# A change to a kernel

A Trainium2 kernel in raw Bass. Each change is traced through the code before it is run; then its result is given, and at the end why.

## The inputs

From the reference program:

~~~python
kernel_name = 'mk_adaln_d1_jaxref_r4_f00bca'
_drawn_inputs = setup_inputs
def setup_inputs(seed: int=0):
    np.random.seed(seed)
    _w = jnp.asarray
    def _L0_attn_setup():
        import jax, jax.numpy as jnp
        import numpy as np
        EPS = 1e-08
        def _combine(c1, c2):
            a1, b1 = c1
            a2, b2 = c2
            return (a1 * a2, a2 * b1 + b2)
        key = jax.random.key(seed)
        ks = jax.random.split(key, 5)
        B, S, D = (4, 512, 256)
        H = 2 * D
        x = jax.random.normal(ks[0], (B, S, D), dtype=jnp.float32)
        rms_scale = jnp.ones((D,), dtype=jnp.float32)
        split_scale = jax.random.uniform(ks[1], (D,), dtype=jnp.float32)
        W_K = jax.random.normal(ks[2], (D, H), dtype=jnp.float32) * D ** (-0.5)
        W_ugg = jax.random.normal(ks[3], (D, 3 * H), dtype=jnp.float32) * D ** (-0.5)
        W_out = jax.random.normal(ks[4], (H, D), dtype=jnp.float32) * H ** (-0.5)
        return {'x': x, 'rms_scale': rms_scale, 'split_scale': split_scale, 'W_K': W_K, 'W_ugg': W_ugg, 'W_out': W_out}
    _L0_attn_in = _L0_attn_setup()
    def _L0_ffn_setup():
        import jax, jax.numpy as jnp
        import numpy as np
        N_EMBED = 256
        FFN_HIDDEN = 1024
        NUM_EXPERTS = 8
        TOP_K = 2
        key = jax.random.key(seed)
        ks = jax.random.split(key, 8)
        d, f, E = (N_EMBED, FFN_HIDDEN, NUM_EXPERTS)
        s_d = 1.0 / np.sqrt(d)
        s_f = 1.0 / np.sqrt(f)
        return {'x': jax.random.normal(ks[0], (2, 512, d), dtype=jnp.float32), 'Wg': jax.random.uniform(ks[1], (d, E), jnp.float32, -s_d, s_d), 'bg': jax.random.uniform(ks[2], (E,), jnp.float32, -s_d, s_d), 'W1': jax.random.uniform(ks[3], (E, d, f), jnp.float32, -s_d, s_d), 'b1': jax.random.uniform(ks[4], (E, f), jnp.float32, -s_d, s_d), 'W2': jax.random.uniform(ks[5], (E, f, d), jnp.float32, -s_f, s_f), 'b2': jax.random.uniform(ks[6], (E, d), jnp.float32, -s_f, s_f)}
    _L0_ffn_in = _L0_ffn_setup()
    _L0_c = _w((lambda *s: np.random.randn(*s).astype(np.float32) * 0.05)(4, 256))
    _L0_wmod = _w((lambda *s: np.random.randn(*s).astype(np.float32) * 0.05)(256, 6 * 256) * 256 ** (-0.5))
    _d = {'L0_attn_x': _L0_attn_in['x'], 'L0_attn_rms_scale': _L0_attn_in['rms_scale'], 'L0_attn_split_scale': _L0_attn_in['split_scale'], 'L0_attn_W_K': _L0_attn_in['W_K'], 'L0_attn_W_ugg': _L0_attn_in['W_ugg'], 'L0_attn_W_out': _L0_attn_in['W_out'], 'L0_ffn_Wg': _L0_ffn_in['Wg'], 'L0_ffn_bg': _L0_ffn_in['bg'], 'L0_ffn_W1': _L0_ffn_in['W1'], 'L0_ffn_b1': _L0_ffn_in['b1'], 'L0_ffn_W2': _L0_ffn_in['W2'], 'L0_ffn_b2': _L0_ffn_in['b2'], 'L0_c': _L0_c, 'L0_wmod': _L0_wmod}
    _x0 = _d['L0_attn_x']
    _d['L0_attn_x'] = jax.random.normal(jax.random.fold_in(jax.random.key(seed), 1), (4, 1024, 256), dtype=_x0.dtype)
    del _x0
    return _d
def setup_inputs(seed=0):
    import zlib
    import numpy as np
    out = dict(_drawn_inputs(seed))
    spreads = {'L0_attn_rms_scale': (1.0, 0.6)}
    factors = {'L0_attn_split_scale': 4.433,
     'L0_attn_W_K': 8.0,
     'L0_ffn_bg': 8.0,
     'L0_ffn_b1': 25.42,
     'L0_ffn_b2': 8.0}
    for name, (base, spread) in spreads.items():
        noise = np.random.default_rng([zlib.crc32(name.encode()), seed]).standard_normal(out[name].shape)
        drawn = base * np.exp(spread * noise) if base else spread * noise
        out[name] = jnp.asarray(drawn.astype(out[name].dtype))
    for name, factor in factors.items():
        out[name] = (out[name] * factor).astype(out[name].dtype)
    return out
~~~

## The kernel

This version passes the check below. Parts that the changes do not touch are left out, as marked.

~~~python
from contextlib import ExitStack
import concourse.bass as bass
from concourse import mybir
F32 = mybir.dt.float32
F32R = mybir.dt.float32r
BF16 = mybir.dt.bfloat16
I32 = mybir.dt.int32
ALU = mybir.AluOpType
ACT = mybir.ActivationFunctionType
AX = mybir.AxisListType.X
D = 256
H = 512
E = 8
# ... lines 14 to 16 left out
TE = 256
MW = 8
DW = D + MW
NG = 8
NB = 4
TOK = NG * T
CAP = TOK
MAGIC = 0x5F3759DF
# ... lines 25 to 31 stand in the diff
KINDS = (("k_ready", 0), ("in_gated", 2), ("scanned", 1), ("o_gated", 3))
X_LOADED = ("x_loaded0", "x_loaded1", "x_loaded2")
SEMAPHORES = (
# ... lines 35 to 38 left out
    "x_stats", "x_scaled", "h_ready", "h_squared", "rms_ready", "xn_ready", "xn_turned", "xn_high", "xn_low",
# ... lines 40 to 46 stand in the diff
    "y_ready", "y_sent0", "y_sent1", "dve_a", "dve_b", "dve_c", "dve_d", "act_own", "pool_own",
)
def build(nc, x, rms, split, W_K, W_ugg, W_out, Wg, bg, W1, b1, W2, b2, c, wmod, out):
    x_rows = x.rearrange("b s d -> (b s) d")
    out_rows = out.rearrange("b s d -> (b s) d")
    Xd = nc.dram_tensor("disp_x", (ZERO + 256, DW), F32, kind="Internal").ap()
# ... lines 53 to 56 left out
    with ExitStack() as ctx:
        def sb(stack, name, shape, dt=F32):
            return stack.enter_context(nc.sbuf_tensor(name, shape, dt))
# ... lines 60 to 92 left out
        pos = sb(ctx, "pos", [128, 2, 4 * NG], I32)
# ... lines 94 to 98 left out
        prei = sb(ctx, "prei", [128, 2, E], I32)
        nf = sb(ctx, "nf", [128, 2, E])
# ... lines 101 to 107 stand in the diff
        kf = sb(ctx, "kf", [128, E])
        kf3 = sb(ctx, "kf3", [128, 4])
        nmint = sb(ctx, "nmint", [128, E], I32)
        tp = [ctx.enter_context(nc.psum_tensor(f"tp{i}", [128, 512], F32)) for i in range(2)]
        mm = [ctx.enter_context(nc.psum_tensor(f"mm{i}", [128, 512], F32)) for i in range(4)]
        yb = [ctx.enter_context(nc.psum_tensor(f"yb{i}", [128, 512], F32)) for i in range(2)]
# ... lines 114 to 131 left out
        with ExitStack() as p2:
# ... lines 133 to 140 left out
            tokb = sb(p2, "tokb", [128, 2], I32)
            wsl = sb(p2, "wsl", [128, 3, 2, 2])
            wB = sb(p2, "wB", [128, 2])
            nom = sb(p2, "nom", [128, 2])
            gbr = sb(p2, "gbr", [128, 2, D])
            fh = sb(p2, "fh", [128, 2, TE], F32R)
            fl = sb(p2, "fl", [128, 2, TE], F32R)
# ... lines 148 to 155 stand in the diff
        b2b = x2f.rearrange("p (e d) -> p e d", e=E)
# ... lines 157 to 167 left out
        nom0 = iof[:, 178:180]
        p32 = iof[:, 196:204].rearrange("p (h i) -> p h i", h=2)
        dump = iof[:, 180:196].rearrange("p (j e) -> p j e", j=2)
        S = {name: ctx.enter_context(nc.semaphore("s_" + name)) for name in SEMAPHORES}
        own = {"dve_a": 0, "dve_b": 0, "dve_c": 0, "dve_d": 0, "act_own": 0, "pool_own": 0}
        def past(e, name, n):
            if n > 0:
                e.wait_ge(S[name], n)
        def bc(ap, j):
            return ap.unsqueeze(1).to_broadcast([128, j, ap.shape[-1]])
        def link(e, ins, name):
            own[name] += 1
            ins.then_inc(S[name], 1)
            e.wait_ge(S[name], own[name])
        def lk(e, ins, name):
            own[name] += 1
            n = own[name]
            ins.then_inc(S[name], 1)
            yield
            e.wait_ge(S[name], n)
# ... lines 188 to 201 left out
        totals, early_totals = yb[1][:, 64:72], tp[0][:, 160:168]
# ... lines 203 to 211 left out
        def split_low(e, n, q):
# ... lines 213 to 222 stand in the diff
                e.reg_load(rs[h], kpk[0:1, h:h + 1])
            return rs
        def count_of(e, rs, n):
            k, half = (e.alloc_register(f"{name}{n}") for name in ("tiles", "half"))
# ... lines 227 to 231 left out
        def more_tiles(e, rs, n, tile):
            k, half = count_of(e, rs, n)
            with e.Fori(0, k):
                tile(None, 2)
            with e.If_ne(half, 0):
                tile(None, 1)
        def counter(e, engine, names):
            rl = {k: e.alloc_register(f"{engine}_{k}") for k in names}
            for r in rl.values():
                e.reg_mov(r, 0)
            def due(name, by):
                e.reg_add(rl[name], rl[name], by)
                e.wait_ge(S[name], rl[name])
                if engine in ("pool", "sp"):
                    e.sem_inc(S["tick_" + engine], 1)
            return rl, due
        def pads_put(e, n):
            for j in range(2):
                e.indirect_dma_start(out=Xm, out_offset=bass.IndirectOffsetOnAxis(ap=prei[:, j, n:n + 1], axis=0),
                                     in_=prem[:, j, :], in_offset=None).then_inc(S["pads_sent1" if n else "pads_sent0"], 16)
        def sp_program(e):
            def load_w1(n):
                raw = wraw[n % 2]
                e.dma_start(raw[:, 0:2048].rearrange("p (c n) -> p c n", c=2),
                            W1[n].rearrange("(c p) n -> p c n", p=128)).then_inc(S[f"raw_loaded{n % 2}"], 16)
# ... lines 257 to 291 left out
            def store_x2(g):
                e.wait_ge(S["x2_ready"], g + 1)
                e.dma_start(rows(out_rows, g), x2b[:, g % 2, :, :]).then_inc(S[f"x2_stored{g % 2}"], 16)
# ... lines 295 to 303 left out
            e.wait_ge(S["sent0"], SENT_EARLY)
            load_w1(1)
            load_w2(1)
            def load_b2(n0, n1):
                e.dma_start(b2b[:, n0:n1, :].rearrange("p e d -> p (e d)"),
                            b2[n0:n1, :].rearrange("e d -> (e d)").partition_broadcast(128)).then_inc(S["b2_loaded1" if n0 else "b2_loaded0"], 16)
            r_pos, r_at, r_last = (e.alloc_register("sp_" + k) for k in ("pos", "at", "last"))
            rl, due = counter(e, "sp", ("rows_turned", "meta_copied"))
            def load(rows_of):
                due("rows_turned", 2)
                due("meta_copied", 2)
                for j in range(2):
                    e.dma_start(xin[:, j, :], rows_of(j)).then_inc(S["rows_loaded"], 16)
            r_zero = e.alloc_register("sp_zero")
            e.wait_ge(S["early_places"], 1)
            e.reg_load(r_zero, earlyint[0:1, 2:3])
            e.wait_ge(S["rest_zeroed"], 32)
# ... lines 321 to 379 stand in the diff
        def pool_program(e):
# ... lines 381 to 392 left out
            e.iota(zfill[:, D + 4:D + 5].bitcast(I32), [[0, 1]], base=0, channel_multiplier=1).then_inc(S["zero_made"], 1)
# ... lines 394 to 402 left out
            for i in range(E // 2):
                e.memset(p32[:, :, i], float(32 ** i)).then_inc(S["iota_made"], 1)
# ... lines 405 to 408 left out
            e.iota(prem[:, :, 4].bitcast(I32), [[128, 2]], base=0, channel_multiplier=1).then_inc(S["meta_made"], 1)
# ... lines 410 to 454 left out
            def ln2_modulate(g):
                b = g // 2
                e.wait_ge(S["x2_scaled"], g + 1)
# ... lines 458 to 462 left out
            def send(g, half):
                name = "sent0" if g < 5 else "sent1"
                e.wait_ge(S["places_ready"], g + 1)
                e.wait_ge(S["weights_ready"], g + 1)
# ... lines 467 to 473 stand in the diff
                if g == 0:
# ... lines 475 to 493 left out
                if g == 2:
                    e.wait_ge(S["pad_places"], 1)
# ... lines 496 to 499 left out
            rl, due = counter(e, "pool", ("y_ready", "meta_copied", "y_sent0", "y_sent1", "gb_loaded"))
            def gather():
                due("meta_copied", 2)
                for j in range(2):
# ... lines 504 to 512 stand in the diff
                if parts == 1:
                    gather()
                if not first:
                    due("y_sent0", 0)
                    due("y_sent1", 0)
                add(0)
                if parts == 2:
                    due("y_ready", 1)
                    gather()
                    due("y_sent0", 16)
                    add(1)
# ... lines 524 to 540 stand in the diff
            gather()
            e.wait_ge(S["x2_stored0"], 16 * (NG // 2))
            e.wait_ge(S["x2_stored1"], 16 * (NG // 2))
            for q in range(6, 8):
# ... lines 545 to 558 stand in the diff
            e.reg_load(r_few, few[0:1, 0:1])
            with e.If_ne(r_few, 0):
                for n in range(1, E):
# ... lines 562 to 567 stand in the diff
                def tile(nth, parts):
                    put(False, parts)
# ... lines 570 to 577 left out
        def act_program(e):
            rl, due = counter(e, "act", ("layer1_done", "layer2_done", "rows_turned"))
# ... lines 580 to 652 left out
            def gate_sigmoid(g):
# ... lines 654 to 705 left out
            def part():
                for k in range(2):
                    due("rows_turned", 1)
                    e.activation(fh[:, k, :], tp[k][:, 0:TE], ACT.Copy).then_inc(S["rows_high"], 1)
# ... lines 710 to 719 left out
            ks = []
            def routing(nth, f):
# ... lines 722 to 733 left out
                if nth == 2:
                    if f == 1:
                        h2t_copy_half(NG - 1, 1)
                    if f == NF:
# ... lines 738 to 744 stand in the diff
                        due("layer1_done", 1)
                        due("layer2_done", 1)
                        bias = b1T[:, n * NF + f:n * NF + f + 1]
                        e.activation(hh[:, f, c_], mm[f % 4][:, c_], ACT.Gelu_apprx_tanh, bias=bias)
                        e.activation(mm[f % 4][:, c_], mm[f % 4][:, c_], ACT.Gelu_apprx_tanh, bias=bias)\
                            .then_inc(S["gelu_done"], 1)
                        if n == 0 and nth is not None:
                            routing(nth, f)
                        if n and nth == 0 and n + 1 < E and f >= 4:
                            split_high(e, n + 1, f)
# ... lines 755 to 766 stand in the diff
                n = 4 * g + hc
# ... lines 768 to 865 left out
            for g in range(NG):
                last = g == NG - 1
# ... lines 868 to 890 left out
            def count_all():
                for j in range(4):
                    e.matmul(totals, ones[:, :], selb[:, j, :], start=(j == 0), stop=False)
                e.matmul(totals, ones[:, :], csum[:, :], start=False, stop=True).then_inc(S["total_counted"], 1)
# ... lines 895 to 916 left out
            e.sem_inc(S["layer2_done"], NF)
            e.wait_ge(S["early_read"], 1)
            turn()
# ... lines 920 to 933 stand in the diff
                    for k in range(2):
                        for t, (a, b) in enumerate(((w1h, fh), (w1h, fl), (w1l, fh))):
                            i = e.matmul(mm[f % 4][:, 0:TE], a[:, k, f * 128:(f + 1) * 128], b[:, k, :],
                                         start=(k == 0 and t == 0), stop=(k == 1 and t == 2))
                    i.then_inc(S["layer1_done"], 1)
                def layer2(f, parts):
# ... lines 940 to 943 left out
                    for j in range(parts):
                        for t, (a, b) in enumerate(((hh, w2h), (hh, w2l), (hl, w2h))):
                            i = e.matmul(yb[0][:, j * D:(j + 1) * D], a[:, f, j * 128:(j + 1) * 128], b[:, f, :],
                                         start=(f == 0 and j == 0 and t == 0), stop=(f == NF - 1 and t == 2),
# ... lines 948 to 953 stand in the diff
                            e.wait_ge(S["split_low1"], 4)
                        layer1(f, parts)
                        if f >= 4:
                            if n == 0 and nth == 0 and f == 4:
                                e.wait_ge(S["x2_ready"], NG)
                            if n == 0 and nth == 0 and f % 2 == 0:
                                e.wait_ge(S["split_low1"], 5 + (f - 4) // 2)
                            if parts == 2 or f < NF - 1:
# ... lines 962 to 968 stand in the diff
                        turn()
                        layer2(NF - 5, parts)
                    if n == 0 and nth == 0:
                        e.wait_ge(S["split_low2"], 1)
# ... lines 973 to 975 left out
                    if n == 0 and nth is not None:
                        routing(nth, NF)
                    for f in range(NF - 3, NF):
# ... lines 979 to 987 stand in the diff
                yield from lk(e, e.tensor_scalar(a.bitcast(I32), v.bitcast(I32), 1, None, ALU.logical_shift_right), "dve_a")
                yield from lk(e, e.tensor_scalar(y.bitcast(I32), a.bitcast(I32), -1, MAGIC, ALU.mult, ALU.add), "dve_a")
                yield from lk(e, e.tensor_tensor(a, y, y, ALU.mult), "dve_a")
                yield from lk(e, e.tensor_tensor(a, a, v, ALU.mult), "dve_a")
                yield from lk(e, e.scalar_tensor_tensor(a, a, -10.0 / 3, a, ALU.add, ALU.mult), "dve_a")
                yield from lk(e, e.scalar_tensor_tensor(y, a, 5.0, y, ALU.add, ALU.mult), "dve_a")
                yield from lk(e, e.tensor_tensor(a, y, y, ALU.mult), "dve_a")
                yield from lk(e, e.scalar_tensor_tensor(a, a, -0.5 * THIRD ** 3, v, ALU.mult, ALU.mult), "dve_a")
                yield from lk(e, e.scalar_tensor_tensor(y, a, 1.5 * THIRD, y, ALU.add, ALU.mult), "dve_a")
# ... lines 997 to 1004 left out
                yield from lk(e, e.tensor_scalar(v, mv[:, q, :, 1], 1e-5, None, ALU.add), "dve_a")
# ... lines 1006 to 1015 left out
                yield from lk(e, e.tensor_scalar(v, ss[:, g % 2, :], 1.0 / D, 1e-34, ALU.mult, ALU.max), "dve_a")
                yield from rsqrt(v, y, a)
                yield from lk(e, e.tensor_tensor(d, v, y, ALU.mult), "dve_a")
                yield from lk(e, e.tensor_scalar(d, d, 1e-8, None, ALU.add), "dve_a")
# ... lines 1020 to 1061 left out
                    link(e, e.tensor_copy(cy[:, hc:hc + 1], ob[:, T - 1:T]), "dve_a")
# ... lines 1063 to 1088 left out
                    yield from lk(e, e.tensor_scalar(v, sm2[:, 2, :], 1.0 / D, 1e-5, ALU.mult, ALU.add), "dve_a")
# ... lines 1090 to 1094 left out
            def top2(g):
                e.wait_ge(S["logits_done"], g + 1)
                m1, m2 = mx1[:, :], mx2[:, :]
                sel1, sel2 = (sel[:, q, :, :] for q in range(2))
                def wide(v):
                    return v.unsqueeze(2).to_broadcast([128, 4, E])
                def first(src, mx, to):
                    yield from lk(e, e.tensor_tensor(rt[:, 0, :, :], src, wide(mx), ALU.is_equal), "dve_b")
                    yield from lk(e, e.tensor_tensor(rt[:, 0, :, :], rt[:, 0, :, :], em8, ALU.mult), "dve_b")
                    yield from lk(e, e.tensor_reduce(rmin[:, :], rt[:, 0, :, :], AX, ALU.min), "dve_b")
                    yield from lk(e, e.tensor_tensor(to, em8, wide(rmin[:, :]), ALU.is_equal), "dve_b")
                yield from lk(e, e.tensor_tensor(Lg[:, :, :], at_logits(g).rearrange("p (j e) -> p j e", j=4),
                                                 bc(bgb[:, :], 4), ALU.add), "dve_b")
                yield from lk(e, e.tensor_reduce(m1, Lg[:, :, :], AX, ALU.max), "dve_b")
                yield from first(Lg[:, :, :], m1, sel1)
                yield from lk(e, e.scalar_tensor_tensor(rt[:, 1, :, :], sel1, -3e38, Lg[:, :, :], ALU.mult, ALU.add), "dve_b")
                yield from lk(e, e.tensor_reduce(m2, rt[:, 1, :, :], AX, ALU.max), "dve_b")
                yield from first(rt[:, 1, :, :], m2, sel2)
                e.tensor_tensor(selb[:, :, :], sel1, sel2, ALU.add).then_inc(S["chosen"], 1)
                yield
                past(e, "weights_ready", g)
                e.tensor_tensor(exw[:, :, 0:E], Lg[:, :, :], wide(m1), ALU.subtract)
                yield
                e.tensor_tensor(exw[:, :, E], m2, m1, ALU.subtract).then_inc(S["gate_diff"], 1)
            def gate_weights(g):
                hm = h2all[:, 4 * g:4 * g + 4, :]
                ex, sg = exw[:, :, :], sgw[:, :, :]
                w0, w1 = (wsum[:, q, :] for q in range(2))
                e.wait_ge(S["gate_sigmoid"], g + 1)
                yield from lk(e, e.tensor_scalar(ex, sg, -1.0, 1.0, ALU.mult, ALU.add), "dve_d")
                yield from lk(e, e.reciprocal(ex, ex), "dve_d")
                yield from lk(e, e.tensor_tensor(ex, sg, ex, ALU.mult), "dve_d")
                yield from lk(e, e.tensor_reduce(w0, ex[:, :, 0:E], AX, ALU.add), "dve_d")
                yield from lk(e, e.scalar_tensor_tensor(w1, w0, 1e-8, ex[:, :, E], ALU.mult, ALU.add), "dve_d")
                yield from lk(e, e.tensor_scalar(w1, w1, 1.0, None, ALU.add), "dve_d")
                yield from lk(e, e.reciprocal(hm[:, :, D], w1), "dve_d")
                e.tensor_tensor(hm[:, :, D + 1], ex[:, :, E], hm[:, :, D], ALU.mult).then_inc(S["weights_ready"], 1)
            def place(g):
# ... lines 1133 to 1157 left out
                e.tensor_tensor(csum[:, :], csum[:, :], kf[:, :], ALU.add).then_inc(S["counted"], 1)
            def pads_go(n0, n1):
                t, x_, v = (prex[:, q, :, n0:n1] for q in range(1, 4))
                dmp = dump[:, :, n0:n1]
                link(e, e.tensor_tensor(t, x_, dmp, ALU.subtract), "dve_a")
                link(e, e.tensor_tensor(t, t, v, ALU.mult), "dve_a")
                link(e, e.tensor_tensor(t, t, dmp, ALU.add), "dve_a")
                e.tensor_scalar(prei[:, :, n0:n1], t, float(DW // MW), float(D // MW), ALU.mult, ALU.add)\
                    .then_inc(S["pad_places"], 1)
# ... lines 1167 to 1170 left out
                link(e, e.tensor_tensor(v, x_, ebase[:, 0:2, :], ALU.is_ge), "dve_a")
                link(e, e.scalar_tensor_tensor(v, selb[:, 0:2, :], 0.5, v, ALU.is_lt, ALU.mult), "dve_a")
# ... lines 1173 to 1175 left out
                link(e, e.tensor_tensor(a, ebase[:, 0:2, :], bc(nf[:, 0, :], 2), ALU.add), "dve_a")
                link(e, e.tensor_tensor(a, x_, a, ALU.is_ge), "dve_a")
                link(e, e.tensor_tensor(v, v, a, ALU.mult), "dve_a")
                pads_go(1, E)
            def counts():
                e.wait_ge(S["total_counted"], 1)
                yield from lk(e, e.tensor_copy(nf[:, 0, :], totals), "dve_a")
                yield from lk(e, e.tensor_scalar(nf[:, 1, :], nf[:, 0, :], -128.0, None, ALU.add), "dve_a")
                e.tensor_scalar(nmint[:, :], nf[:, 1, :], 0.0, None, ALU.max).then_inc(S["counts_ready"], 1)
# ... lines 1185 to 1197 stand in the diff
                yield from lk(e, e.scalar_tensor_tensor(kf2[:, 0, :], kf2[:, 0, :], 2.0, kf2[:, 1, :], ALU.add, ALU.add), "dve_a")
# ... lines 1199 to 1207 stand in the diff
            e.wait_ge(S["mod_made"], 2)
            e.tensor_copy(mb[:, 0, 0:D], yb[0][:, 0:D]).then_inc(S["mod0_copied"], 1)
            e.wait_ge(S["mod0_copied"], 2)
            e.wait_ge(S["x_scaled"], 1)
            link(e, e.tensor_tensor(hb[:, 0, :, :], hb[:, 0, :, :], bc(mod(0, 1), 4), ALU.mult), "dve_a")
# ... lines 1213 to 1247 left out
            e.sem_inc(S["y_taken"], 1)
            e.reg_mov(rl["dve_c"], own["dve_c"])
            def mark(ins):
                ins.then_inc(S["dve_c"], 1)
# ... lines 1252 to 1256 left out
            def columns():
                due("rows_loaded", 32)
                e.tensor_reduce(xm[:, :, 0:4], xin[:, :, D:D + 4].unsqueeze(3), AX, ALU.max).then_inc(S["meta_copied"], 1)
                e.tensor_reduce(xm[:, :, 4:6].bitcast(I32), xin[:, :, D + 4:D + 6].bitcast(I32).unsqueeze(3), AX, ALU.max)\
                    .then_inc(S["meta_copied"], 1)
            ks = []
# ... lines 1263 to 1266 left out
            for q in FIRST[2:]:
                split_low(e, 0, q)
            add_y(g)
            chains = {"stats": ln2_stats(g), "top_6": top2(g - 1), "place_6": place(g - 1), "weights_6": gate_weights(g - 1),
                      "top_7": top2(g), "place_7": place(g), "weights_7": gate_weights(g), "counts": counts(),
                      "tiles": tile_counts()}
            def go(n, *names):
                for _ in range(n):
                    for name in names:
                        next(chains[name], None)
            def ln2_last(step):
                hv = h2all[:, 4 * g:4 * g + 4, 0:D]
                if step == 0:
                    e.wait_ge(S["x2_scaled"], NG)
                    link(e, e.tensor_tensor(hv, hv, bc(mod(g // 2, 4), 4), ALU.mult), "dve_a")
                else:
                    e.tensor_tensor(hv, hv, bc(mod(g // 2, 3), 4), ALU.add).then_inc(S["h2_ready"], 1)
            def routing(nth, f):
# ... lines 1285 to 1288 left out
                if nth == 1:
                    go((4, 4, 4, 9, 0, 0, 0, 0)[f], "top_6")
                    if f in (4, 5):
                        ln2_last(f - 4)
                    go((0, 0, 0, 0, 0, 0, 4, 9)[f], "place_6")
                if nth == 2:
                    go((4, 9, 0, 0, 0, 0, 0, 0)[f], "weights_6")
# ... lines 1296 to 1320 stand in the diff
                        2: lambda: e.tensor_tensor(c_, b, xm[:, :, 0:2], ALU.mult),
                        3: lambda: e.tensor_reduce(wB[:, :], c_, AX, ALU.add),
# ... lines 1323 to 1332 stand in the diff
                        w_ = slice(0, 128 * parts)
                        e.tensor_tensor(hl[:, f, w_], mm[f % 4][:, w_], hh[:, f, w_].bitcast(F32), ALU.subtract)\
                            .then_inc(S["hidden_low"], 1)
                        if f in small:
# ... lines 1337 to 1343 stand in the diff
                                split_high(e, n + 1, f)
# ... lines 1345 to 1349 left out
                    columns()
# ... lines 1351 to 1374 stand in the diff
            sp_program(e)
# ... lines 1376 to 1403 left out
~~~

## The check

Each version is built for the chip and then run in the instruction-level simulator with its race detector on. The run must end, and the outputs must be finite and agree with the reference within bounds. A version can fail by a data race, a semaphore race, a deadlock, NaN or inf, wrong values, a read of memory that it has not written, or a refusal by the build. The simulator fills memory that was never written with NaN and refuses most reads of bytes that still belong to an earlier tile.

## Change 1, to the kernel above

~~~diff
--- before.py
+++ after.py
@@ -25,7 +25,8 @@
 THIRD = 3.0 / 8
 SENT_EARLY = 16 * 8 * 5
 SENT_SOON = 16 * 8
-SENT_LATE = 16 * 8 * 3
+LATE = ("late0", "late1", "late2")
+NEXT = 2
 FIRST = (0, 2, 1, 3)
 EARLY = 5
 ZERO = E * CAP + E * 256
@@ -40,7 +41,7 @@
     "hx_ready", "main_done", "in_gated", "k_ready", "out_gated", "u_gated", "w_ready", "scanned",
     "o_gated", "projected", "x2_ready", "x2_stored0", "x2_stored1",
     "x2_summed", "x2_mean", "x2_squared", "x2_stats", "x2_scaled", "h2_ready", "h2_turned", "h2t_copied", "logits_done",
-    "chosen", "ranked", "ranks_read", "places_ready", "sent0", "sent1", "counted", "early_counted", "early_read", "early_places", "total_counted", "counts_ready", "gate_diff", "gate_sigmoid", "weights_ready", "pad_places", "pads_sent0",
+    "chosen", "ranked", "ranks_read", "places_ready", "sent0", "sent1", "late0", "late1", "late2", "counted", "early_counted", "early_read", "after_read", "early_places", "total_counted", "counts_ready", "gate_diff", "gate_sigmoid", "weights_ready", "pad_places", "pads_sent0",
     "pads_sent1", "few_ready", "pads_done", "meta_made", "meta_copied", "gb_loaded", "tick_pool", "tick_sp",
     "raw_loaded0", "raw_loaded1", "split_high1", "split_high2", "split_low1", "split_low2", "rows_loaded",
     "rows_turned", "rows_high", "rows_low", "layer1_done", "gelu_done", "hidden_low", "layer2_done", "y_taken",
@@ -101,7 +102,8 @@
         few = sb(ctx, "few", [128, 1], I32)
         gl = sb(ctx, "gl", [128, 1])
         early = sb(ctx, "early", [128, 3])
-        earlyint = sb(ctx, "earlyint", [1, 3], I32)
+        after = sb(ctx, "after", [128, 4])
+        earlyint = sb(ctx, "earlyint", [1, 6], I32)
         ncmp = sb(ctx, "ncmp", [128, 2, E, 14])
         kf2 = sb(ctx, "kf2", [128, 2, E])
         kpk = sb(ctx, "kpk", [128, 2], I32)
@@ -148,8 +150,6 @@
             hh = sb(p2, "hh", [128, NF, TE], F32R)
             hl = sb(p2, "hl", [128, NF, TE], F32R)
             ysb = sb(p2, "ysb", [128, 2, D])
-            ysbl = sb(p2, "ysbl", [128, 2, D])
-            tokl = sb(p2, "tokl", [128, 2], I32)
             ytmp = sb(p2, "ytmp", [128, 2, D])
             tokn = sb(p2, "tokn", [128, 2], I32)
         x2f = x2b[:, :, :, :].rearrange("p a j d -> p (a j d)")
@@ -213,10 +213,10 @@
             r = slice(q * 512, (q + 1) * 512)
             e.wait_ge(S["split_high1" if q < 4 else "split_high2"], 4 * n + (FIRST.index(q) if n == 0 and q < 4 else q % 4) + 1)
             e.tensor_tensor(SL[n % 2][:, r], wraw[n % 2][:, r], SH[n % 2][:, r].bitcast(F32), ALU.subtract)\
-                .then_inc(S["split_low1" if q < (5 if n else 6) else "split_low2"], 1)
+                .then_inc(S["split_low1" if q < (6, 8, 5)[min(n, 2)] else "split_low2"], 1)
         def split_done(e, n):
-            e.wait_ge(S["split_low1"], 6 + 5 * n)
-            e.wait_ge(S["split_low2"], 2 + 3 * n)
+            e.wait_ge(S["split_low1"], 9 + 5 * n if n else 6)
+            e.wait_ge(S["split_low2"], 2 + 3 * max(n - 1, 0))
         def counts_of(e):
             rs = [e.alloc_register(f"counts{h}") for h in range(2)]
             for h in range(2):
@@ -321,59 +321,64 @@
             e.wait_ge(S["pads_sent0"], 32)
             e.sem_inc(S["rows_turned"], 2)
             e.sem_inc(S["meta_copied"], 2)
-            for n in range(E):
-                if n == 1:
-                    e.wait_ge(S["pads_done"], 1)
-                if n:
-                    e.reg_load(r_last, nmint[0:1, n:n + 1])
-                e.reg_mov(r_pos, 0)
+            def rows_at(n):
                 def rows_of(j):
                     e.reg_alu(r_at, r_pos, r_last, ALU.min)
                     e.reg_add(r_at, r_at, n * CAP)
                     e.reg_add(r_pos, r_pos, 128)
                     return Xd[bass.ds(e.snap(r_at, min_val=0, max_val=E * CAP - 128), 128), :]
-                def first_rows_of(j):
-                    e.reg_add(r_at, r_pos, r_zero)
-                    e.reg_add(r_pos, r_pos, 128)
-                    return Xd[bass.ds(e.snap(r_at, min_val=0, max_val=ZERO + 128), 128), :]
-                def early_rows_of(j):
-                    e.reg_alu(r_at, r_pos, r_last, ALU.min)
-                    e.reg_add(r_at, r_at, r_zero)
-                    e.reg_add(r_pos, r_pos, 128)
-                    return Xd[bass.ds(e.snap(r_at, min_val=0, max_val=ZERO), 128), :]
-                def tile(nth, parts):
-                    if n or nth is None:
-                        load(rows_of)
-                    else:
-                        load(early_rows_of if nth else first_rows_of)
-                if n == 0:
-                    tile(0, 2)
-                    e.wait_ge(S["x2_scaled"], NG - 1)
-                    e.wait_ge(S["x2_stored0"], 16 * (NG // 2))
-                    load_b2(0, 1)
-                    e.wait_ge(S["early_places"], 4)
-                    e.reg_load(r_last, earlyint[0:1, 0:1])
-                    e.wait_ge(S["sent1"], SENT_SOON)
-                    tile(1, 2)
-                    store_x2(NG - 1)
-                    for nth in range(2, EARLY):
-                        tile(nth, 2)
-                    e.wait_ge(S["counts_ready"], 2)
-                    e.reg_load(r_last, nmint[0:1, 0:1])
-                    e.reg_load(r_pos, earlyint[0:1, 1:2])
-                    e.wait_ge(S["sent1"], SENT_LATE)
-                    ks = counts_of(e)
-                else:
-                    tile(0, 2)
+                return rows_of
+            def first_rows_of(j):
+                e.reg_add(r_at, r_pos, r_zero)
+                e.reg_add(r_pos, r_pos, 128)
+                return Xd[bass.ds(e.snap(r_at, min_val=0, max_val=ZERO + 128), 128), :]
+            def early_rows_of(j):
+                e.reg_alu(r_at, r_pos, r_last, ALU.min)
+                e.reg_add(r_at, r_at, r_zero)
+                e.reg_add(r_pos, r_pos, 128)
+                return Xd[bass.ds(e.snap(r_at, min_val=0, max_val=ZERO), 128), :]
+            e.reg_mov(r_pos, 0)
+            load(first_rows_of)
+            e.wait_ge(S["x2_scaled"], NG - 1)
+            e.wait_ge(S["x2_stored0"], 16 * (NG // 2))
+            load_b2(0, 1)
+            e.wait_ge(S["early_places"], 7)
+            e.reg_load(r_last, earlyint[0:1, 0:1])
+            e.wait_ge(S["sent1"], SENT_SOON)
+            load(early_rows_of)
+            store_x2(NG - 1)
+            load(early_rows_of)
+            e.wait_ge(S["x2_scaled"], NG)
+            e.wait_ge(S["x2_stored1"], 16 * (NG // 2))
+            load_b2(1, E)
+            load(early_rows_of)
+            split_done(e, 0)
+            load_w1(2)
+            load(early_rows_of)
+            e.reg_mov(r_pos, 0)
+            e.reg_load(r_last, earlyint[0:1, 3:4])
+            e.reg_load(r_zero, earlyint[0:1, 5:6])
+            for i in range(NEXT):
+                load(early_rows_of)
+            e.wait_ge(S["counts_ready"], 2)
+            e.reg_load(r_last, nmint[0:1, 0:1])
+            e.reg_load(r_pos, earlyint[0:1, 1:2])
+            for q, late in enumerate(LATE):
+                e.wait_ge(S[late], 16 * len(range(q, 16, len(LATE))))
+            ks = counts_of(e)
+            for n in range(E):
+                if n == 1:
+                    e.wait_ge(S["pads_done"], 1)
+                    e.reg_load(r_pos, earlyint[0:1, 4:5])
+                if n > 1:
+                    e.reg_mov(r_pos, 0)
+                if n:
+                    e.reg_load(r_last, nmint[0:1, n:n + 1])
+                    load(rows_at(n))
                     if n + 2 < E:
                         split_done(e, n)
                         load_w1(n + 2)
-                more_tiles(e, ks, n, tile)
-                if n == 0:
-                    e.wait_ge(S["x2_scaled"], NG)
-                    e.wait_ge(S["x2_stored1"], 16 * (NG // 2))
-                    load_b2(1, E)
-                    load_w1(2)
+                more_tiles(e, ks, n, lambda nth, parts: load(rows_at(n)))
                 if n + 2 < E:
                     load_w2(n + 2)
             load(lambda j: Xd[0:128, :])
@@ -467,7 +472,11 @@
                 e.wait_ge(S["pads_sent0"], 32)
                 e.wait_ge(S["pads_zeroed"], 16 * E)
                 for j in range(4 * g + 2 * half, 4 * g + 2 * half + 2):
-                    for p in (pos[:, 0, :], pos[:, 1, :]):
+                    for q, p in enumerate((pos[:, 0, :], pos[:, 1, :])):
+                        if g > 5:
+                            k = 2 * (j - 24) + q
+                            name = LATE[k % len(LATE)]
+                            past(e, name, 16 * (k // len(LATE)))
                         e.indirect_dma_start(out=Xd, out_offset=bass.IndirectOffsetOnAxis(ap=p[:, j:j + 1], axis=0),
                                              in_=h2all[:, j, :], in_offset=None).then_inc(S[name], 16)
             for g in range(NG):
@@ -504,9 +513,9 @@
                     e.indirect_dma_start(out=gbr[:, j, :], out_offset=None, in_=modd.rearrange("b (n d) -> (b n) d", d=D),
                                          in_offset=bass.IndirectOffsetOnAxis(ap=xm[:, j, 5:6].bitcast(I32), axis=0))\
                         .then_inc(S["gb_loaded"], 16)
-            def add(j, tok=tokb, y=ysb):
-                e.indirect_dma_start(out=out_rows, out_offset=bass.IndirectOffsetOnAxis(ap=tok[:, j:j + 1], axis=0),
-                                     in_=y[:, j, :], in_offset=None, compute_op=ALU.add)\
+            def add(j):
+                e.indirect_dma_start(out=out_rows, out_offset=bass.IndirectOffsetOnAxis(ap=tokb[:, j:j + 1], axis=0),
+                                     in_=ysb[:, j, :], in_offset=None, compute_op=ALU.add)\
                     .then_inc(S["y_sent1" if j else "y_sent0"], 16)
             def put(first, parts):
                 due("y_ready", 1)
@@ -524,17 +533,8 @@
                     e.reg_add(rl["y_sent1"], rl["y_sent1"], 16)
                 else:
                     e.reg_add(rl["y_sent0"], rl["y_sent0"], 16)
-            def put_behind(tok=tokb, y=ysb):
-                due("y_ready", 2)
-                gather()
-                due("y_sent0", 0)
-                due("y_sent1", 0)
-                add(0, tok, y)
-                due("y_sent0", 16)
-                add(1, tok, y)
-                e.reg_add(rl["y_sent1"], rl["y_sent1"], 16)
             def splits(n):
-                e.wait_ge(S["split_low1"], 6 + 5 * n)
+                e.wait_ge(S["split_low1"], 9 + 5 * n)
                 for q in range(5, 8):
                     split_low(e, n, q)
             e.reg_mov(rl["meta_copied"], 2)
@@ -545,14 +545,12 @@
                 split_low(e, 0, q)
             put(True, 2)
             put(False, 2)
-            send(NG - 2, 0)
-            send(NG - 2, 1)
+            for g in (NG - 2, NG - 1):
+                for half in range(2):
+                    send(g, half)
+                    if g == NG - 2 or half == 0:
+                        put(False, 2)
             put(False, 2)
-            send(NG - 1, 0)
-            send(NG - 1, 1)
-            put_behind()
-            put_behind(tokl, ysbl)
-            splits(1)
             e.wait_ge(S["pad_places"], 2)
             e.wait_ge(S["few_ready"], 1)
             r_few = e.alloc_register("pool_few")
@@ -562,6 +560,7 @@
                     pads_put(e, n)
                 e.wait_ge(S["pads_sent1"], 32 * (E - 1))
             e.sem_inc(S["pads_done"], 1)
+            put(False, 2)
             e.wait_ge(S["counts_ready"], 2)
             ks = counts_of(e)
             for n in range(E):
@@ -738,7 +737,7 @@
                         gate_sigmoid(NG - 1)
                 if nth in (3, 4) and f < 4:
                     split_high(e, 1, 4 * (nth - 3) + f)
-            for n in range(E):
+            def tile_of(n):
                 def tile(nth, parts):
                     c_ = slice(0, 128 * parts)
                     for f in range(NF):
@@ -755,12 +754,17 @@
                     part()
                     if n == 0 and nth is not None:
                         routing(nth, NF)
-                for nth in range(1 if n else EARLY):
-                    tile(nth, 2)
-                if n == 0:
-                    e.wait_ge(S["counts_ready"], 2)
-                    ks.extend(counts_of(e))
-                more_tiles(e, ks, n, tile)
+                return tile
+            for nth in range(EARLY):
+                tile_of(0)(nth, 2)
+            for i in range(NEXT):
+                tile_of(1)(EARLY + i, 2)
+            e.wait_ge(S["counts_ready"], 2)
+            ks.extend(counts_of(e))
+            for n in range(E):
+                if n:
+                    tile_of(n)(0, 2)
+                more_tiles(e, ks, n, tile_of(n))
         def pe_program(e):
             rl, due = counter(e, "pe", ("hidden_low", "y_taken", "rows_loaded", "rows_low"))
             def main_part(g, hc, part):
@@ -920,14 +924,10 @@
             project(NG - 1, 2)
             project(NG - 1, 3)
             ks = []
-            for n in range(E):
+            def tile_of(n):
                 s = n % 2
                 w1h, w1l = (t[s][:, 0:2048].rearrange("p (c n) -> p c n", c=2) for t in (SH, SL))
                 w2h, w2l = (t[s][:, 2048:4096].rearrange("p (c n) -> p c n", c=NF) for t in (SH, SL))
-                if n == 0:
-                    e.wait_ge(S["split_low1"], 2)
-                else:
-                    split_done(e, n)
                 def layer1(f, parts):
                     if f >= 4:
                         due("hidden_low", 1)
@@ -948,6 +948,10 @@
                                          skip_group_check=True)
                     i.then_inc(S["layer2_done"], 1)
                 def tile(nth, parts):
+                    if n == 0 and nth == 0:
+                        e.wait_ge(S["split_low1"], 2)
+                    elif (n == 1 and nth == EARLY) or (n > 1 and nth == 0):
+                        split_done(e, n)
                     due("rows_low", 2)
                     for f in range(NF):
                         if n == 0 and nth == 0 and f == 4:
@@ -962,7 +966,7 @@
                                 layer2(f - 4, parts)
                         if n == 0 and nth is not None:
                             routing(nth, f)
-                        if n == 0 and nth == EARLY - 1 and f == 3:
+                        if n == 1 and nth == EARLY + NEXT - 1 and f == 3:
                             e.wait_ge(S["counts_ready"], 2)
                             ks.extend(counts_of(e))
                     if parts == 1:
@@ -979,9 +983,15 @@
                         if n == 0 and nth == 0 and f == NF - 2:
                             e.wait_ge(S["split_low2"], 2)
                         layer2(f, parts)
-                for nth in range(1 if n else EARLY):
-                    tile(nth, 2)
-                more_tiles(e, ks, n, tile)
+                return tile
+            for nth in range(EARLY):
+                tile_of(0)(nth, 2)
+            for i in range(NEXT):
+                tile_of(1)(EARLY + i, 2)
+            for n in range(E):
+                if n:
+                    tile_of(n)(0, 2)
+                more_tiles(e, ks, n, tile_of(n))
         def dve_program(e):
             rl, due = counter(e, "dve", ("gelu_done", "rows_high", "layer2_done", "y_taken", "y_sent0", "y_sent1", "rows_loaded", "gb_loaded", "dve_c"))
             def rsqrt(v, y, a):
@@ -1185,13 +1195,29 @@
             def early_rows():
                 e.wait_ge(S["early_counted"], 1)
                 link(e, e.tensor_tensor(early[:, 0:1], early_totals[:, 0:1], early[:, 2:3], ALU.mult), "dve_a")
+                e.tensor_copy(after[:, 3:4], early_totals[:, 1:2]).then_inc(S["after_read"], 1)
+                e.wait_ge(S["after_read"], 1)
                 e.sem_inc(S["early_read"], 1)
                 e.tensor_scalar(early[:, 1:2], early[:, 0:1], float(EARLY * TE), None, ALU.min).then_inc(S["early_places"], 1)
                 e.tensor_scalar(earlyint[0:1, 0:1], early[0:1, 0:1], -128.0, 0.0, ALU.add, ALU.max).then_inc(S["early_places"], 1)
                 e.tensor_scalar(earlyint[0:1, 1:2], early[0:1, 0:1], float(EARLY * TE), None, ALU.min).then_inc(S["early_places"], 1)
+                e.wait_ge(S["after_read"], 1)
+                link(e, e.scalar_tensor_tensor(after[:, 0:1], after[:, 3:4], 128.0, after[:, 3:4], ALU.is_ge, ALU.mult), "dve_a")
+                e.tensor_scalar(after[:, 1:2], after[:, 0:1], float(NEXT * TE), None, ALU.min)
+                e.tensor_scalar(earlyint[0:1, 3:4], after[0:1, 0:1], -128.0, 0.0, ALU.add, ALU.max).then_inc(S["early_places"], 1)
+                e.tensor_scalar(earlyint[0:1, 4:5], after[0:1, 0:1], float(NEXT * TE), None, ALU.min).then_inc(S["early_places"], 1)
+                link(e, e.tensor_scalar(after[:, 2:3], after[:, 0:1], 128.0, None, ALU.is_lt), "dve_a")
+                e.tensor_scalar(earlyint[0:1, 5:6], after[0:1, 2:3], float(ZERO - CAP), float(CAP), ALU.mult, ALU.add).then_inc(S["early_places"], 1)
+                link(e, e.tensor_scalar(after[:, 2:3], after[:, 1:2], float(CAP), None, ALU.add), "dve_a")
+                link(e, e.tensor_scalar(after[:, 0:1], after[:, 0:1], float(CAP), None, ALU.add), "dve_a")
             def tile_counts():
                 e.wait_ge(S["counts_ready"], 1)
+                yield from lk(e, e.tensor_reduce(kf3[:, 2:3], nf[:, 1, 1:E], AX, ALU.min), "dve_a")
+                yield from lk(e, e.tensor_scalar(few[:, :], kf3[:, 2:3], 0.0, None, ALU.is_lt), "dve_a")
+                e.sem_inc(S["few_ready"], 1)
+                e.wait_ge(S["pad_places"], 2)
                 yield from lk(e, e.tensor_scalar(nf[:, :, 0], nf[:, :, 0], early[:, 1:2], float(TE), ALU.subtract, ALU.add), "dve_a")
+                yield from lk(e, e.tensor_scalar(nf[:, :, 1], nf[:, :, 1], after[:, 1:2], None, ALU.subtract), "dve_a")
                 yield from lk(e, e.tensor_tensor(ncmp[:, :, :, :], nf[:, :, :].unsqueeze(3).to_broadcast([128, 2, E, 14]),
                                                  thr.unsqueeze(1).to_broadcast([128, 2, E, 14]), ALU.is_gt), "dve_a")
                 yield from lk(e, e.tensor_reduce(kf2[:, :, :], ncmp[:, :, :, :], AX, ALU.add), "dve_a")
@@ -1199,9 +1225,6 @@
                 yield from lk(e, e.tensor_tensor(kf2[:, 0, :], kf2[:, 0, :], iof[:, 196:204], ALU.mult), "dve_a")
                 yield from lk(e, e.tensor_reduce(kf3[:, 0:2], kf2[:, 0, :].rearrange("p (h i) -> p h i", h=2), AX, ALU.add), "dve_a")
                 e.tensor_copy(kpk[:, :], kf3[:, 0:2]).then_inc(S["counts_ready"], 1)
-                yield
-                yield from lk(e, e.tensor_reduce(kf3[:, 2:3], nf[:, 1, 1:E], AX, ALU.min), "dve_a")
-                e.tensor_scalar(few[:, :], kf3[:, 2:3], 0.0, None, ALU.is_lt).then_inc(S["few_ready"], 1)
             weave(ln1_stats(0))
             e.wait_ge(S["mod_made"], 1)
             e.tensor_scalar(mb[:, 0, D:2 * D], mm[3][:, 0:D], 1.0, None, ALU.add).then_inc(S["mod0_copied"], 1)
@@ -1296,25 +1319,25 @@
                     go((0, 0, 0, 3, 3, 3, 4, 9)[f], "top_7")
                 if nth == 3:
                     go((0, 0, 4, 9, 0, 0, 0, 0)[f], "place_7", "weights_7")
-                    if f == 5:
+                    if f > 3:
+                        split_low(e, 1, f - 4)
+                if nth == 4:
+                    if 0 < f < 5:
+                        split_low(e, 1, f + 3)
+                    if f == 6:
                         go(20, "counts")
-                    if f == 6:
-                        go(20, "tiles")
-                if nth == 4:
-                    if f < 5:
-                        split_low(e, 1, f)
-                    if f == 6:
+                if nth == 5:
+                    if f == 1:
                         pads_where()
-                    if f == 7:
-                        ks.extend(counts_of(e))
-            for n in range(E):
-                if n == 1:
-                    e.wait_ge(S["b2_loaded1"], 16)
+                    go((0, 0, 0, 4, 4, 4, 9, 0)[f], "tiles")
+                if nth == EARLY + NEXT - 1 and f == 7:
+                    ks.extend(counts_of(e))
+            def tile_of(n):
                 def tile(nth, parts):
-                    alone = n == 0 and nth == EARLY - 1
+                    early_tile = nth is not None and (n == 0 or nth >= EARLY)
                     a, b, c_ = (wsl[:, q, :, :] for q in range(3))
                     at = xm[:, :, 2:4]
-                    last = early[:, 0:1] if n == 0 and nth is not None else float((n + 1) * CAP)
+                    last = (after if n else early)[:, 0:1] if early_tile else float((n + 1) * CAP)
                     small = {
                         0: lambda: e.tensor_tensor(a, at, nom[:, :].unsqueeze(2).to_broadcast([128, 2, 2]), ALU.is_ge),
                         1: lambda: e.scalar_tensor_tensor(b, at, last, a, ALU.is_lt, ALU.mult),
@@ -1323,10 +1346,10 @@
                         4: lambda: e.tensor_scalar(nom[:, :], nom[:, :], float(TE), None, ALU.add),
                         5: lambda: e.tensor_reduce(tokn[:, :], xm[:, :, 4:5].bitcast(I32), AX, ALU.max),
                     }
-                    if alone:
+                    if nth == EARLY + NEXT - 1:
                         small[6] = lambda: e.tensor_scalar(nom[:, :], nom0, early[:, 1:2], None, ALU.add)
-                    if nth == 0:
-                        mark(e.tensor_scalar(nom[:, :], nom0, float(n * CAP), None, ALU.add))
+                    if nth == 0 or nth == EARLY:
+                        mark(e.tensor_scalar(nom[:, :], nom0, after[:, 2:3] if n == 1 and nth == 0 else float(n * CAP), None, ALU.add))
                         due("dve_c", 1)
                     for f in range(NF):
                         due("gelu_done", 1)
@@ -1337,7 +1360,7 @@
                             if f > 0:
                                 due("dve_c", 1)
                             mark(small[f]())
-                        if n == 0 and nth is not None:
+                        if early_tile:
                             routing(nth, f)
                         if n and nth == 0 and n + 1 < E:
                             if f < 4:
@@ -1351,24 +1374,29 @@
                     due("layer2_done", NF)
                     if n == 0 and nth == 0:
                         e.wait_ge(S["b2_loaded0"], 16)
-                    yt = ytmp if n == 0 and nth is not None else yb[1][:, :].rearrange("p (j d) -> p j d", j=2)
+                    if nth == EARLY:
+                        e.wait_ge(S["b2_loaded1"], 16)
+                    yt = ytmp if early_tile else yb[1][:, :].rearrange("p (j d) -> p j d", j=2)
                     e.tensor_tensor(yt[:, 0:parts, :], yb[0][:, 0:parts * D].rearrange("p (j d) -> p j d", j=parts),
                                     bc(b2b[:, n, :], parts), ALU.add).then_inc(S["y_taken"], 1)
                     due("y_taken", 1)
-                    tok, y = (tokl, ysbl) if alone else (tokb, ysb)
                     for j in range(parts):
                         sent = "y_sent1" if j else "y_sent0"
-                        if alone:
-                            e.reg_add(rl[sent], rl[sent], 16)
-                        elif not (nth == 0 and n == 0):
+                        if not (nth == 0 and n == 0):
                             due(sent, 16)
-                        mark(e.tensor_reduce(tok[:, j:j + 1], tokn[:, j:j + 1].unsqueeze(2), AX, ALU.max))
+                        mark(e.tensor_reduce(tokb[:, j:j + 1], tokn[:, j:j + 1].unsqueeze(2), AX, ALU.max))
                         due("dve_c", 1)
-                        e.scalar_tensor_tensor(y[:, j, :], yt[:, j, :], wB[:, j:j + 1], gbr[:, j, :],
+                        e.scalar_tensor_tensor(ysb[:, j, :], yt[:, j, :], wB[:, j:j + 1], gbr[:, j, :],
                                                ALU.mult, ALU.mult).then_inc(S["y_ready"], 1)
-                for nth in range(1 if n else EARLY):
-                    tile(nth, 2)
-                more_tiles(e, ks, n, tile)
+                return tile
+            for nth in range(EARLY):
+                tile_of(0)(nth, 2)
+            for i in range(NEXT):
+                tile_of(1)(EARLY + i, 2)
+            for n in range(E):
+                if n:
+                    tile_of(n)(0, 2)
+                more_tiles(e, ks, n, tile_of(n))
         block = ctx.enter_context(nc.Block())
         @block.sync
         def _(e):
~~~

### Trace

1. Hunks in order.
- Constants: `SENT_LATE` goes; `LATE` (three names) and `NEXT = 2` arrive.
- Semaphores `late0..2` and `after_read` are added.
- SBUF: `after` [128,4] is new, `earlyint` grows to 6 columns, `ysbl`/`tokl` go.
- `split_low`/`split_done`: new thresholds.
- SP: five early loads for expert 0, two for expert 1, `load_b2(1, E)` and `load_w1(2)` moved earlier, late waits.
- Pool: late semaphores in `send`, `put_behind` removed, a new order of sends and puts, `splits(1)` removed.
- ACT, PE, DVE: `tile_of(n)`, with tiles 5 and 6 run for expert 1.
- DVE: `early_rows` fills `after`; `tile_counts` is reordered; routing is rescheduled.

2. Send counts. For g 6 and 7, j runs 24..31 and k = 2*(j-24)+q runs 0..15. `late0` takes k = 0,3,..,15 (6 sends); `late1` and `late2` take 5 each. SP waits `16 * len(range(q, 16, 3))`, which is 96, 80, 80. `past` asks 16*(k//3): k=3 asks `late0` 16, k=15 asks 80 with five earlier sends. Each semaphore has one DMA in flight, so the full counts mean the data landed. `sent1` now takes only g=5: 4*2*16 = 128 = `SENT_SOON`.

3. `early_places`. SP first waits 1 and reads `earlyint[2:3]`, so one increment lies in unprinted lines. The old body printed three and SP waited 4. Three are added, and SP waits 7, so columns 0, 1, 3, 4 and 5 are all written before their `reg_load`s.

4. Does `early_read` release tp[0] too soon? The first reader is linked, the copy to `after[:,3:4]` increments `after_read`, DVE waits it, and only then comes `sem_inc(S["early_read"])`. PE cannot overwrite `early_totals` under the second read.

5. Order within `after`. Column 1 is written without a link, but the next linked DVE instruction completes before column 1 is read. ScalarE/VectorE queues are strict FIFO in the Trainium skill's PSUM page, yet the skill's VectorE page warns that a same-engine read-after-write needs a wait. Here a wait on a later instruction of that queue stands between. Column 2 is rewritten after `earlyint[5:6]` read it, a write behind a read on the in-order queue. Column 0 is finally count+CAP, column 2 min(count,512)+CAP.

6. Rows for expert 1, count 450: `r_last` = 322, `r_zero` = 4096. Positions 0,128 give rows 0..255; 256 gives 256..383; 384 clamps to rows 322..449, and `nom` masks those below 384. The later tile starts at `r_pos` = 450 with `nom` = CAP+450. With count 700 the early tiles cover 0..511 and the rest starts at 512. With count 100 the gate gives 0, `r_zero` = ZERO, `r_last` = 0, and `last` = CAP makes every weight zero.

7. Can those loads meet sends in flight? Count ≥128 keeps reads below the early count, whose rows come from groups whose sends were waited (`SENT_EARLY` is visible, then `SENT_SOON`). Later sends and pads use higher positions. The exact groups counted at `early_counted` are unprinted; the same totals already bound expert 0's early reads.

8. Split counters. `split_low1`: n=0 gives 6, n=1 gives 8 (14 in all), each later n gives 5. `split_done(1)` asks 14, `split_done(2)` 19, and `splits(n)` 9+5n = 19 for n=2. `split_low2`: 2, then 0, then 3: asked 2, 2, 5. All eight chunks of n=1 must come from DVE: nth 3, f 4..7 gives q 0..3; nth 4, f 1..4 gives q 4..7. ACT makes high chunk q=4+f at nth 4, f 0..3, one step ahead. PE waits `split_done(e, 1)` at nth 5. No cycle, no missing chunk.

9. SP's moved loads. `load_b2(1, E)` overwrites x2b. It still has `x2_scaled` NG and `x2_stored1` 64 ahead, with `x2_stored0` 64 waited earlier. DVE needs `x2_scaled` NG only at nth 1, whose rows are already issued, so the wait before the nth 3 load can end. `load_w1(2)` writes wraw[0] behind `split_done(e, 0)`; Pool's q 6,7 precede its first put. DVE takes `b2_loaded1` at nth 5, before it reads `b2b[:, 1]`.

10. Pool order: put 0, put 1, send(6,0), put 2, send(6,1), put 3, send(7,0), put 4, send(7,1), put 5, pads, `pads_done`, put 6. That is seven puts for seven tiles. send(6,0) needs `weights_6`, finished at DVE nth 2 f 1, whose gather lay in put 1. send(7,0) needs place/weights 7, done at nth 3 f 3. Put 6 gathers for the eighth tile, whose load needs the late sends and counts; all are issued ahead of put 6. Pads need `pad_places` 2 (nth 5 f 1) and `few_ready` (nth 5 f 3), neither of which needs put 5.

11. Removing `put_behind` also removed a separate y buffer. DVE now takes `due(sent, 16)` for every tile but the first, so `ysb` and `tokb` are free before rewriting. Pool keeps the due of both y_sent counters before `add(0)` and of y_sent0 before `add(1)`, which orders the accumulates across experts.

12. `tile_counts` changes `nf` column 1, which `pads_where` reads. It first waits `pad_places` 2, issued at f 1, while the chain starts at f 3; no self-deadlock. `few` is computed before the subtraction and `nmint` in `counts`. Both planes of column 1 lose min(count,512), and expert 1 keeps its fixed tile, so no +TE is due. The chain needs about 10 steps; 21 are given, finished at f 5.

13. Does DVE read `kpk` too early? The wait that followed its write has moved away. `counts_of` on DVE comes at nth 6 f 7; between them the y section of tile 5 marks later DVE instructions and waits `due("dve_c", 1)`. That completion follows the copy on the in-order queue. SP, Pool, PE and ACT wait `counts_ready` 2 explicitly; PE does so at nth 6 f 3, after DVE nth 5.

14. `nom` and y buffers: nth 5 resets `nom` to CAP; nth 6 f 6 sets expert 0's remainder, behind the f 4 update with a due between. Then n=1, nth 0 takes `after[:, 2:3]`. `yt` is `ytmp` for tiles 5 and 6; yb[1] holding `totals` is read at nth 4 f 6. Loop trips agree on all engines: 5+2, then the counted tiles, one fixed for each n≥1.

15. Weighing. Nothing found leads to a failure. The riskiest access is the early read of expert 1 rows during sends 6 and 7, closed by `earlyint[0:1, 3:4]` clamping with `e.wait_ge(S["sent1"], SENT_SOON)`. Next is the `kpk` read, closed by the y-section dues. The forecast is that the version should pass.

Verdict before the run: it passes the check (chance of passing: 83 in 100).

### Result

The version failed with a data race.

~~~text
RaceCondition: Single-core race (core 0)
WRITE(after) without proper synchronization with prior op READ(after) which is DVE instruction #748, but this WRITE is only synchronized with DVE instructions through #747.
Prior Instruction I-12060 : DVE TensorScalarPtr wait:S[s_dve_a]>=292 out=[dt.int32@earlyint_set+5:[[6, 1], [1, 1]]] in=[dt.float32@after_set+2:[[4, 1], [1, 1]], 30720, 4096] op0=AluOpType.mult reverse0=False op1=AluOpType.add reverse1=False apply_transpose=False is_tensor_scalar_addr=False is_scalar_tensor_tensor=False is_tensor_tensor_scan=False negate_second_output=False  update:S[s_early_places]++1
Current Instruction I-12061 : DVE TensorScalarPtr out=[dt.float32@after_set+2:[[4, 128], [1, 1]]] in=[dt.float32@after_set+1:[[4, 128], [1, 1]], 4096] op0=AluOpType.add reverse0=False op1=AluOpType.bypass reverse1=False apply_transpose=False is_tensor_scalar_addr=False is_scalar_tensor_tensor=False is_tensor_tensor_scan=False negate_second_output=False  update:S[s_dve_a]++1
~~~

## Trying a fix

I-12060 is the DVE write of `earlyint[0:1, 5:6]`, which reads `after[0:1, 2:3]` as instruction #748. I-12061 is the next `link`, which writes `after[:, 2:3]`. The wait shown on I-12060, `s_dve_a` at 292, covers the preceding `is_lt` link, so the write is synchronized only through #747. #748 increments `early_places`, and DVE never waits for that. The line of the change that reuses column 2 for min(count, 512)+CAP set this off; step 5 trusted queue order there. A repair that keeps the rewrite of column 2 must complete #748 before it. SP's threshold counts seven increments, of which #748 gives the last, so DVE can wait for 7 itself. The neighbouring uses hold: earlier reads of column 0 and the write of column 1 precede the `is_lt` link, whose wait covers them.

~~~diff
--- before.py
+++ after.py
@@ -1209,4 +1209,5 @@
                 link(e, e.tensor_scalar(after[:, 2:3], after[:, 0:1], 128.0, None, ALU.is_lt), "dve_a")
                 e.tensor_scalar(earlyint[0:1, 5:6], after[0:1, 2:3], float(ZERO - CAP), float(CAP), ALU.mult, ALU.add).then_inc(S["early_places"], 1)
+                e.wait_ge(S["early_places"], 7)
                 link(e, e.tensor_scalar(after[:, 2:3], after[:, 1:2], float(CAP), None, ALU.add), "dve_a")
                 link(e, e.tensor_scalar(after[:, 0:1], after[:, 0:1], float(CAP), None, ALU.add), "dve_a")
~~~

The added wait stands between the read of column 2 and its rewrite, and it depends only on increments issued earlier. One of the seven is likely in an unprinted line; if the total were smaller, SP's own wait for 7 would already deadlock. No memory is added. The remaining risk is a later fault hidden by this one, such as a buffer alias under the earlier `split_low(e, 1, ...)` or the early reads of expert 1. Chance of passing: 77 in 100.

The patched version passed the check.

The pass shows that waiting for `early_places` at 7 between the reader and the rewrite closes the reported fault and that nothing further fails this check; it was not run on a chip. The patch cures the fault and keeps the whole change, giving up only the back-to-back issue of those two instructions. The count of seven rests on six printed increments and one likely in left-out lines, as the try says.

## Why change 1 failed

The rule that decides the case comes from the message: queue order on the Vector engine does not order an instruction's read before a later instruction's overwrite of the same bytes. The overwrite needs a wait before it that covers the read. Before the change `after` did not exist, and the printed lines of `early_rows` wrote each column of `early` and `earlyint` at most once, so no such pair arose.

For a chip the case is unclear. The Trainium skill's PSUM page calls the VectorE queue strict FIFO. Its VectorE page measures stale data for a same-engine read after a write with no semaphore between, and says the drain is no data-visibility fence. The failing pair is a write after a read, and it was not run on a chip.

The trace in hindsight. Step 5 went wrong. It reached the exact pair and closed it with "a write behind a read on the in-order queue", taking issue order as enough without testing it against the kernel's own waits. The same step noted that a read after a write needs a wait, yet exempted the reverse direction on the strict-FIFO statement alone.

The printed lines showed the gap. The reader ends in `.then_inc(S["early_places"], 1)`, the writer follows directly, and `link` places `e.wait_ge(S[name], own[name])` after its own instruction. The nearest contrast is column 0 in the same function. Its last reader before the final rewrite is the linked `is_lt` instruction, and the wait of that link stands before the rewrite, so step 5 should have demanded the same for column 2.

Step 15 then said nothing led to a failure and ranked the expert 1 loads as the riskiest access. The trace named no second fault, and the patched version showed none.

To carry over. When a Vector chain reuses a scratch column, find for each overwrite a wait that stands before it and covers the column's last reader. A `link` on the overwriting instruction waits too late, and queue order does not satisfy the race detector.
